# Finer-grained completion signals for the row-index tables, with earlier gathers of the routed blocks and a later transpose inside the second block

A Trainium2 kernel in raw Bass, reviewed for correctness before it was run.

## The reference

~~~python
import numpy as np
import jax
import jax.numpy as jnp
def _softmax(x, axis=-1):
    return jax.nn.softmax(x, axis=axis)
def _gelu(x):
    return jax.nn.gelu(x, approximate=True)
def _silu(x):
    return jax.nn.silu(x)
def _sigmoid(x):
    return jax.nn.sigmoid(x)
def _layernorm(x, axis=-1, eps=1e-05):
    m = jnp.mean(x, axis=axis, keepdims=True)
    v = jnp.var(x, axis=axis, keepdims=True)
    return (x - m) / jnp.sqrt(v + eps)
def _scatter_add(tgt, idx, src, axis=0):
    return tgt.at[idx].add(src)
def _segment_sum(src, seg, n):
    return jax.ops.segment_sum(src, seg, n)
kernel_name = 'mk_adaln_ffn_d1_seqx_r4_1ecc4f'
def setup_inputs(seed: int=0):
    np.random.seed(seed)
    _w = jnp.asarray
    def _rec_inputs():
        import jax
        import jax.numpy as jnp
        _rk = jax.random.key(seed)
        x = 7.22e-05 + 1 * jax.random.normal(jax.random.fold_in(_rk, 1), (8, 256, 1024), jnp.float32)
        _lenS = 256 - jax.random.randint(jax.random.fold_in(_rk, 7), (8,), 0, max(1, 256 // 4) + 1, jnp.int32)
        _lenS2 = 256 - jax.random.randint(jax.random.fold_in(_rk, 8), (8,), 0, max(1, 256 // 4) + 1, jnp.int32)
        itok_B_2_6 = jax.random.randint(jax.random.fold_in(_rk, 11), (8,), 2, 7, jnp.int32)
        return (x, itok_B_2_6)
    x, itok_B_2_6 = _rec_inputs()
    def _L0_cond_setup():
        import jax, jax.numpy as jnp
        import numpy as np
        B, N, H, F = (4, 128, 1024, 2752)
        L, R, RANK = (1, 16, 16)
        SCALE = 0.5
        key = jax.random.key(seed)
        ks = jax.random.split(key, 12)
        nrm = lambda k, shape, fan: jax.random.normal(k, shape, jnp.float32) * fan ** (-0.5)
        inp = {'x': jax.random.normal(ks[0], (B, N, H), jnp.float32), 'W_gate': nrm(ks[1], (F, H), H), 'W_up': nrm(ks[2], (F, H), H), 'W_down': nrm(ks[3], (H, F), F), 'A_gate': nrm(ks[4], (L, R, RANK, H), H), 'B_gate': nrm(ks[5], (L, R, F, RANK), RANK), 'A_up': nrm(ks[6], (L, R, RANK, H), H), 'B_up': nrm(ks[7], (L, R, F, RANK), RANK), 'A_down': nrm(ks[8], (L, R, RANK, F), F), 'B_down': nrm(ks[9], (L, R, H, RANK), RANK), 'lora_indices': jax.random.randint(ks[10], (B,), 0, R), 'layer_idx': 0}
        return inp
    _L0_cond_all = _L0_cond_setup()
    _L0_cond_in = {k: v for k, v in _L0_cond_all.items() if k in ('W_gate', 'W_up', 'W_down', 'A_gate', 'B_gate', 'A_up', 'B_up', 'A_down', 'B_down')}
    del _L0_cond_all
    def _L0_ffn_setup():
        import jax, jax.numpy as jnp
        import numpy as np
        TOP_K = 2
        key = jax.random.key(seed)
        k0, k1, k2 = jax.random.split(key, 3)
        B, S, D, H, E = (4, 512, 1024, 1024, 8)
        sc = 1.0 / np.sqrt(D).astype(np.float32)
        x = jax.random.normal(k0, (B, S, D), dtype=jnp.float32)
        W_gate = jax.random.normal(k1, (D, E), dtype=jnp.float32) * sc
        b_gate = jnp.zeros((E,), dtype=jnp.float32)
        W_e = jax.random.normal(k2, (E, D, H), dtype=jnp.float32) * sc
        b_e = jnp.zeros((E, H), dtype=jnp.float32)
        return {'x': x, 'W_gate': W_gate, 'b_gate': b_gate, 'W_e': W_e, 'b_e': b_e}
    _L0_ffn_all = _L0_ffn_setup()
    _L0_ffn_in = {k: v for k, v in _L0_ffn_all.items() if k in ('W_gate', 'b_gate', 'W_e', 'b_e')}
    del _L0_ffn_all
    return {'x': x, 'itok_B_2_6': itok_B_2_6, 'L0_cond_W_gate': _L0_cond_in['W_gate'], 'L0_cond_W_up': _L0_cond_in['W_up'], 'L0_cond_W_down': _L0_cond_in['W_down'], 'L0_cond_A_gate': _L0_cond_in['A_gate'], 'L0_cond_B_gate': _L0_cond_in['B_gate'], 'L0_cond_A_up': _L0_cond_in['A_up'], 'L0_cond_B_up': _L0_cond_in['B_up'], 'L0_cond_A_down': _L0_cond_in['A_down'], 'L0_cond_B_down': _L0_cond_in['B_down'], 'L0_ffn_W_gate': _L0_ffn_in['W_gate'], 'L0_ffn_b_gate': _L0_ffn_in['b_gate'], 'L0_ffn_W_e': _L0_ffn_in['W_e'], 'L0_ffn_b_e': _L0_ffn_in['b_e']}
def reference(x, itok_B_2_6, L0_cond_W_gate, L0_cond_W_up, L0_cond_W_down, L0_cond_A_gate, L0_cond_B_gate, L0_cond_A_up, L0_cond_B_up, L0_cond_A_down, L0_cond_B_down, L0_ffn_W_gate, L0_ffn_b_gate, L0_ffn_W_e, L0_ffn_b_e):
    import jax
    import jax.numpy as jnp
    def _L0_cond_ref(x, W_gate, W_up, W_down, A_gate, B_gate, A_up, B_up, A_down, B_down, lora_indices, layer_idx):
        import jax, jax.numpy as jnp
        import numpy as np
        B, N, H, F = (4, 128, 1024, 2752)
        L, R, RANK = (1, 16, 16)
        SCALE = 0.5
        def lora_add(base, inp, A, B):
            Ab = A[layer_idx][lora_indices]
            Bb = B[layer_idx][lora_indices]
            t = jnp.einsum('bri,bni->bnr', Ab, inp)
            return base + jnp.einsum('bor,bnr->bno', Bb, t) * SCALE
        gate = lora_add(jnp.einsum('bnh,fh->bnf', x, W_gate), x, A_gate, B_gate)
        up = lora_add(jnp.einsum('bnh,fh->bnf', x, W_up), x, A_up, B_up)
        act = jax.nn.silu(gate) * up
        down = lora_add(jnp.einsum('bnf,hf->bnh', act, W_down), act, A_down, B_down)
        return down
    def _L0_ffn_ref(x, W_gate, b_gate, W_e, b_e):
        import jax, jax.numpy as jnp
        import numpy as np
        TOP_K = 2
        logits = x @ W_gate + b_gate
        _, top_idx = jax.lax.top_k(logits, TOP_K)
        y_all = jax.nn.relu(jnp.einsum('bsd,edh->bseh', x, W_e) + b_e)
        y = jnp.take_along_axis(y_all, top_idx[..., None], axis=2)
        return y.mean(axis=2)
    x = x + _L0_ffn_ref(_L0_cond_ref(x, L0_cond_W_gate, L0_cond_W_up, L0_cond_W_down, L0_cond_A_gate, L0_cond_B_gate, L0_cond_A_up, L0_cond_B_up, L0_cond_A_down, L0_cond_B_down, itok_B_2_6, 0), L0_ffn_W_gate, L0_ffn_b_gate, L0_ffn_W_e, L0_ffn_b_e)
    return x
_drawn_inputs = setup_inputs
def setup_inputs(seed=0):
    import zlib
    import numpy as np
    out = dict(_drawn_inputs(seed))
    spreads = {'L0_ffn_b_gate': (0.0, 0.1), 'L0_ffn_b_e': (0.0, 0.1)}
    factors = {}
    for name, (base, spread) in spreads.items():
        noise = np.random.default_rng([zlib.crc32(name.encode()), seed]).standard_normal(out[name].shape)
        drawn = base * np.exp(spread * noise) if base else spread * noise
        out[name] = jnp.asarray(drawn.astype(out[name].dtype))
    for name, factor in factors.items():
        out[name] = (out[name] * factor).astype(out[name].dtype)
    return out
~~~

## The kernel before

This version passed the check below.

Parts that the change does not touch are left out, as marked.

~~~python
from contextlib import ExitStack
import concourse.bass as bass
from concourse import mybir
F32 = mybir.dt.float32
F32R = mybir.dt.float32r
BF16 = mybir.dt.bfloat16
I32 = mybir.dt.int32
U32 = mybir.dt.uint32
ALU = mybir.AluOpType
ACT = mybir.ActivationFunctionType
AX = mybir.AxisListType
T = 2048
H = 1024
F = 2752
NG = 4
NC = 22
NU = 65
S2 = 43
NE = 8
ET = 12
NB = 41
RW = 3
XAT = [S2 + 4, S2 + 7, S2 + 10, S2 + 13]
EARLY = {(0, 0): S2 + 3, (0, 1): S2 + 5, (0, 2): S2 + 7, (0, 3): S2 + 9, (0, 4): S2 + 15, (0, 5): S2 + 16,
# ... lines 25 to 54 left out
def build(nc, xp, xn, wp, agu, bgu, bdn, itok, wgt, wgb, bg, we, be, cst_f, cst_i, ident_d, ut_d, out):
    pieces = piece_list()
    at = {p: i for i, p in enumerate(pieces)}
    LT = [(12 + t, h, t % 2) for h in range(2) for t in range(4)]
    LT_AT = {(q, h): m for m, (q, h, _) in enumerate(LT)}
    NP = len(pieces)
    ctx = ExitStack()
    with ctx:
        def sb(name, shape, dt):
            return ctx.enter_context(nc.sbuf_tensor(name, shape, dt))
        def sem(name):
            return ctx.enter_context(nc.semaphore(name))
        XO, AO = 0, 8192
        BO = AO + 21 * 1024 + 512
        LO = BO + 2 * 512
        LA = 38 * 32 + 96
        RN = LO + 2 * LA
        R = sb("R", [128, RN], F32R)
        ring = sb("ring", [128, RW * 2048], F32R)
        TT = sb("TT", [96, 3, 512], F32R)
        raw = sb("raw", [128, RW, 1024], F32)
        AB = sb("AB", [128, 2240], F32)
# ... lines 77 to 95 left out
        idx_d = sb("idx_d", [128, 8, 2], U32)
        gidx = sb("gidx", [128, NB], U32)
        sidx = sb("sidx", [128, NB], U32)
        meta = sb("meta", [128, 136], I32)
        msk = sb("msk", [128, 16, 8], BF16)
        oh = sb("oh", [128, 2, 16, 8], BF16)
        posi = sb("posi", [128, 3, 32], U32)
        PS = ctx.enter_context(nc.psum_tensor("PS", [128, 8, 512], F32))
# ... lines 104 to 141 left out
        s_rk = sem("s_rk")
        s_ep, s_er, s_ee = sem("s_ep"), sem("s_er"), sem("s_ee")
        s_ge = [sem("s_ge0"), sem("s_ge1")]
        s_oe, s_pos, s_ob = sem("s_oe"), sem("s_pos"), sem("s_ob")
        s_f, s_f0, s_f1 = sem("s_f"), sem("s_f0"), sem("s_f1")
        s_oh, s_pm, s_meta = sem("s_oh"), sem("s_pm"), sem("s_meta")
        s_bias, s_zc, s_ba = sem("s_bias"), sem("s_zc"), sem("s_ba")
        s_gd = [sem(f"s_gd{i}") for i in range(3)]
        s_tp, s_tc, s_tlo = sem("s_tp"), sem("s_tc"), sem("s_tlo")
        s_blk, s_zr, s_sc = sem("s_blk"), sem("s_zr"), sem("s_sc")
        y_d = nc.dram_tensor("y_scratch", (T, H), F32).ap()
        tok1 = cf[:, 0:16]
# ... lines 154 to 159 left out
        cB = ci[:, 0:22]
        cD = ci[:, 22:24]
        block = ctx.enter_context(nc.Block())
        def logit_unit(o):
            return 2 * (o // 3)
        @block.sync
        def _(sp):
            def load(i):
                kind, a, b = pieces[i]
                if i >= RW:
                    sp.wait_ge(s_lo, i - RW + 1)
                if kind == "x":
                    src = xp[a * 4 + b]
                elif kind == "w":
                    src = wp[b]
                else:
                    src = we[a, b]
                sp.dma_start(raw[:, i % RW, :], src).then_inc(s_raw[i % RW], 16)
            def wb_before(n):
                g, s = divmod(n, 16)
                if s < 2:
                    return "w", g, 55 + s
                return "w", g + 1, logit_unit(4 * (s - 2) + 3) + 7
            def load_wb(n):
                if n >= 2:
                    sp.wait_ge(s_lm, 4 * (n - 1))
                sp.dma_start(ytp[:, (n % 2) * 512:(n % 2) * 512 + 512],
                             wgb[n % 16].partition_broadcast(128)).then_inc(s_wb[n % 2], 16)
            def load_bias(ex):
                if ex < 2:
                    sp.wait_ge(s_ee, 2)
                    sp.wait_ge(s_ll, 2 * NG)
                    sp.wait_ge(s_bl, 26 * NG)
                else:
                    sp.wait_ge(s_meta, 1)
                    sp.wait_ge(s_ba, sp.value_load(meta[0:1, 3 * NB + ex - 2:3 * NB + ex - 1], min_val=1, max_val=NB + 1))
                if ex:
                    sp.wait_ge(s_bias, 16 * ex)
                sp.dma_start(AB[:, (ex % 2) * 1024:(ex % 2) * 1024 + 1024],
                             be[ex].partition_broadcast(128)).then_inc(s_bias, 16)
            sp.dma_start(raw[:, 0, 0:512], wp[0][:, 0:512]).then_inc(s_w0, 16)
            load(1)
            sp.dma_start(raw[:, 0, 512:1024], wp[0][:, 512:1024]).then_inc(s_raw[0], 16)
            sp.dma_start(lorai[:, :], itok.partition_broadcast(128)).then_inc(s_c, 16)
            sp.dma_start(ci[:, :], cst_i).then_inc(s_c, 16)
            load(2)
            for dst, src in ((ident[:, :], ident_d), (ut[:, :], ut_d), (cf[:, :], cst_f), (wg_s[:, :, :], wgt),
                             (bg_s[:, :], bg.partition_broadcast(128))):
                sp.dma_start(dst, src).then_inc(s_cb, 16)
            wb = {}
            for n in range(48):
                wb.setdefault(at[wb_before(n)], []).append(n)
            for i in range(RW, len(pieces)):
                for n in wb.get(i, ()):
                    load_wb(n)
                if i in (at["e", 1, 0], at["e", 1, 2]):
                    load_bias(pieces[i][2] // 2)
                if pieces[i][0] == "e" and pieces[i][1] >= 2 and pieces[i][2] == 3:
                    load_bias(pieces[i][1])
                load(i)
        pool = Jobs()
# ... lines 221 to 255 left out
            e.dma_start(out[g * 512:(g + 1) * 512, :], xn[g * 512:(g + 1) * 512, :]).then_inc(s_x0, 16)
            if g == 0:
                e.dma_start(out[T:T + 128, :], xn[0:128, :]).then_inc(s_x0, 16)
        for g in range(NG):
            pool.add(g * NU - 30, gather_a, g)
            for i in range(26):
                n = g * 26 + i
                p2 = n - 2
                pool.add(b_use(p2 // 26, p2 % 26) - 6 if n >= 2 else -20, gather_b, g, i)
            pool.add(g * NU + 10, lambda e, g=g: (e.wait_ge(s_pe, g * NU + 6), copy_x(e, g)))
            pool.add(g * NU + NU - 11, store_y, g, 0, 0, 4)
            if g < NG - 1:
                pool.add(g * NU + NU - 0.5, store_y, g, 1, 0, 4)
            else:
                for t in range(4):
                    pool.add(g * NU + NU - 0.5, store_y, g, 1, t, t + 1)
        flat = ybuf[:, :, :].rearrange("p a n -> p (a n)")
        RT = flat[:, 0:672]
        OR = flat[:, 672:2720].bitcast(BF16).rearrange("p (q r) -> p q r", r=128)
        OB = flat[:, 2720:2720 + 32 * NB].bitcast(BF16).rearrange("p (s t a b) -> p s t a b", s=2, t=16, a=2)
        def block_hots(e):
            for s in range(2):
                e.wait_ge(s_pos, s + 1)
                e.tensor_tensor(OB[:, s, :, 1], OB[:, s, :, 0], tok1[:, 0:1].rearrange("p (t b) -> p t b", b=1)
                                .to_broadcast([128, 16, NB]), ALU.mult).then_inc(s_ob, 1)
                e.wait_ge(s_ob, 2 * s + 1)
                e.tensor_tensor(OB[:, s, :, 0], OB[:, s, :, 0], thr.rearrange("p (t b) -> p t b", b=1)
                                .to_broadcast([128, 16, NB]), ALU.mult).then_inc(s_ob, 1)
        def gather_y(e, b):
            if b < 2:
                e.wait_ge(s_ee, 2)
                e.wait_ge(s_act, NG * NC)
                e.wait_ge(s_yst, 16 * 2 * (NG - 1))
                e.indirect_dma_start(out=early_y(b), out_offset=None, in_=y_d[0:128 * ET, :],
                                     in_offset=ioa(gidx[:, b:b + 1])).then_inc(s_ge[b], 16)
                return
            if b == 2:
                e.wait_ge(s_pm, 2)
            if b >= 5:
                e.wait_ge(s_tp, b - 2)
            e.indirect_dma_start(out=ybuf[:, b % 3, :], out_offset=None, in_=y_d,
                                 in_offset=ioa(gidx[:, b:b + 1])).then_inc(s_gd[b % 3], 16)
        def early_y(b):
            return sbuf2[:, 2 * b:2 * b + 2, :].rearrange("p a n -> p (a n)")
        pool.add(unit_down(NG - 1, 0, 5), lambda e: (gather_y(e, 0), gather_y(e, 1)))
        def y_lo(e, b):
            e.wait_ge(s_tc, b + 1)
            e.tensor_tensor(ring_t(b % 2, 1), ytp[:, :], ring_t(b % 2, 0), ALU.subtract).then_inc(s_tlo, 1)
        def add_bias(e, b):
            side, ready = 0, 16
            if b >= 2:
                side = e.value_load(meta[0:1, b:b + 1], min_val=0, max_val=1)
                ready = e.value_load(meta[0:1, 2 * NB + b:2 * NB + b + 1], min_val=16, max_val=16 * NE)
            e.wait_ge(s_zc, b + 1)
            e.wait_ge(s_bias, ready)
            z = sbuf2[:, 2 * (b % 2):2 * (b % 2) + 2, :].rearrange("p a n -> p (a n)")
            e.tensor_tensor(z, z, AB[:, bass.ds(e.snap(side * 1024), 1024)] if b >= 2 else AB[:, 0:1024], ALU.add).then_inc(s_ba, 1)
        def scatter(e, b):
            e.wait_ge(s_zr, b + 1)
            if b:
                e.wait_ge(s_sc, 16 * b)
            else:
                e.wait_ge(s_x0, 16 * (NG + 1))
            e.indirect_dma_start(out=out, out_offset=ioa(sidx[:, b:b + 1]),
                                 in_=sbuf2[:, 2 * (b % 2):2 * (b % 2) + 2, :].rearrange("p a n -> p (a n)"),
                                 in_offset=None, compute_op=ALU.add).then_inc(s_sc, 16)
        act = Jobs()
        dve = Jobs()
        def arrived(e, i):
            e.wait_ge(s_raw[i % RW], 16 * (i // RW + 1))
        def piece_dst(i, part):
            kind, a, b = pieces[i]
            if kind == "x":
                o = XO + part * 4096 + b * 1024
                return R[:, o:o + 1024]
            if kind == "e":
                return s_w_t(a, b, part)
            return ring_t(a * NU + b, part)
        def early_after(e, k):
            j = 8 * e + k - 4
            return unit_down(NG - 1, 1, j) if j >= 0 else unit_up(NG - 1, NC - 1)
        def split_hi(e, i):
            kind, a, b = pieces[i]
            if i == 0:
                e.wait_ge(s_w0, 16)
                e.activation(ring_t(0, 0)[:, 0:512], raw[:, 0, 0:512], ACT.Copy).then_inc(s_w0h, 1)
                return
            if i == 1:
                arrived(e, 1)
                e.activation(piece_dst(1, 0), raw[:, 1, :], ACT.Copy).then_inc(s_w0h, 1)
# ... lines 346 to 485 left out
        def best(e, q, t, n):
            e.wait_ge(s_L, n)
            for r in range(q, q + t):
                m = e.max(mx[:, r, :], Lg[:, r, :])
            m.then_inc(s_L, 1)
            e.wait_ge(s_L, n + 1)
# ... lines 492 to 567 left out
        def blk_hi(e, b):
# ... lines 569 to 575 left out
            if b >= 2:
                e.wait_ge(s_blk, b)
            tp = PS[:, 2 * (b % 2):2 * (b % 2) + 2, :].rearrange("p a n -> p (a n)")
            e.wait_ge(s_tlo, b)
            e.activation(ytp[:, :], tp, ACT.Copy)
            e.activation(ring_t(b % 2, 0), tp, ACT.Copy).then_inc(s_tc, 1)
        def blk_out(e, b):
            e.wait_ge(s_blk, b + 2)
            if b >= 2:
                e.wait_ge(s_sc, 16 * (b - 1))
            z = PS[:, 4 + 2 * (b % 2):6 + 2 * (b % 2), :]
            y = sbuf2[:, 2 * (b % 2):2 * (b % 2) + 2, :]
            e.activation(y, z, ACT.Copy).then_inc(s_zc, 1)
            e.wait_ge(s_ba, b + 2)
            e.activation(y, y, ACT.Relu, scale=0.5).then_inc(s_zr, 1)
        def blocks_in_use(e):
            e.wait_ge(s_meta, 1)
            return e.value_load(meta[0:1, 3 * NB + 7:3 * NB + 8], min_val=32, max_val=NB)
        def when(e, used, b, fn, *args):
            if b < 32:
                fn(*args)
            elif b < NB:
                with e.If(used > b):
                    fn(*args)
        @block.gpsimd
        def _(e):
            e.memset(R[:, LO:LO + LA].bitcast(F32), 0.0).then_inc(s_init, 1)
            e.memset(R[:, LO + LA:RN].bitcast(F32), 0.0).then_inc(s_ba, 1)
            pool.run(e)
            block_hots(e)
            y_lo(e, 1)
            add_bias(e, 0)
            scatter(e, 0)
            for b in range(2, 4):
                gather_y(e, b)
            used = blocks_in_use(e)
            for b in range(1, NB):
                when(e, used, b + 1, y_lo, e, b + 1)
                when(e, used, b + 3, gather_y, e, b + 3)
                when(e, used, b, add_bias, e, b)
                when(e, used, b, scatter, e, b)
            e.wait_ge(s_sc, e.value_load(meta[0:1, 3 * NB + 6:3 * NB + 7], min_val=16 * 32, max_val=16 * NB))
        @block.scalar
        def _(e):
            act.run(e)
            blk_hi(e, 0)
            blk_hi(e, 1)
            blk_out(e, 0)
            used = blocks_in_use(e)
            for b in range(2, NB):
                when(e, used, b, blk_hi, e, b)
                if b:
                    when(e, used, b - 1, blk_out, e, b - 1)
            when(e, used, NB - 1, blk_out, e, NB - 1)
        def linker(e, n):
            n = [n]
            def link(ins):
                n[0] += 1
                ins.then_inc(s_v, 1)
                e.wait_ge(s_v, n[0])
            return link
        def adapter_rows(e):
            link = linker(e, 0)
            e.wait_ge(s_c, 32)
            link(e.tensor_copy(loraf[:, :], lorai[:, :]))
            link(e.scalar_tensor_tensor(out=idx_a[:, :], in0=loraf[:, :], scalar=128.0,
                                        in1=ci[:, 24:25].to_broadcast([128, 8]), op0=ALU.mult, op1=ALU.add))
            l3 = loraf[:, :].rearrange("p (b o) -> p b o", o=1)
            link(e.scalar_tensor_tensor(out=idx_b[:, :, :], in0=l3.to_broadcast([128, 8, NC]), scalar=352.0,
                                        in1=cB.rearrange("p (o c) -> p o c", o=1).to_broadcast([128, 8, NC]),
                                        op0=ALU.mult, op1=ALU.add))
            e.scalar_tensor_tensor(out=idx_d[:, :, :], in0=l3.to_broadcast([128, 8, 2]), scalar=32.0,
                                   in1=cD.rearrange("p (o c) -> p o c", o=1).to_broadcast([128, 8, 2]),
                                   op0=ALU.mult, op1=ALU.add).then_inc(s_idx, 3)
        dve.add(-5.435, adapter_rows)
        e_or = AB[:, 1024:1792].bitcast(BF16).rearrange("p (t r) -> p t r", r=128)
        e_ob = AB[:, 1792:1816].bitcast(BF16).rearrange("p (t a b) -> p t a b", t=ET, a=2)
        e_before = AB[:, 1820:1834]
        e_rank = AB[:, 1834:1846]
        e_pm = AB[:, 1846:1860]
        short = loraf[:, 0:1]
        def rows_of(e, link, pm_a, pm_b, pm, lo, hi):
            n = hi - lo
            link(e.tensor_copy(pm[:, 0:n], pm_a))
            link(e.tensor_tensor(pm[:, 0:n], pm[:, 0:n], pm_b, ALU.add))
            e.tensor_scalar(gidx[:, lo:hi], pm[:, 0:n], -1.0, 0.0, ALU.add, ALU.max)
            link(e.tensor_scalar(pm[:, n:2 * n], pm[:, 0:n], 0.0, dump, ALU.is_equal, ALU.mult))
            link(e.scalar_tensor_tensor(out=sidx[:, lo:hi], in0=pm[:, 0:n], scalar=-1.0, in1=pm[:, n:2 * n],
                                        op0=ALU.add, op1=ALU.add))
        def early_hots(e):
            link = linker(e, 3)
            e.wait_ge(s_ll, 2 * NG)
            e.wait_ge(s_ep, 1)
            link(e.memset(e_before, 0.0))
            for t in range(ET):
                link(e.tensor_tensor(e_before[:, t + 1:t + 2], e_before[:, t:t + 1], PS[:, 5, t:t + 1], ALU.add))
            link(e.tensor_scalar(short, e_before[:, ET:ET + 1], -1.0, 256.0, ALU.mult, ALU.add))
            link(e.tensor_scalar(short, short, 0.0, None, ALU.max))
            link(e.tensor_tensor(e_rank, e_before[:, 0:ET], PS[:, 5, 16:16 + ET], ALU.add))
            link(e.scalar_tensor_tensor(out=e_rank, in0=msk[:, 0:ET, 0], scalar=-4096.0, in1=e_rank,
                                        op0=ALU.mult, op1=ALU.add))
            with nc.allow_low_precision(reason="whole numbers under 2^13"):
                link(e.tensor_scalar(posi[:, 0, 0:ET], e_rank, 4096.0, None, ALU.add))
            e.tensor_scalar(posi[:, 1, 0:ET], posi[:, 0, 0:ET], 7, None, ALU.logical_shift_right)
            link(e.tensor_scalar(posi[:, 2, 0:ET], posi[:, 0, 0:ET], 127, None, ALU.bitwise_and))
            for a in range(2):
                link(e.tensor_tensor(e_ob[:, :, a], io_b[:, 0:2].rearrange("p (o b) -> p o b", o=1).to_broadcast([128, ET, 2]),
                                     posi[:, 1, 0:ET].rearrange("p (t o) -> p t o", o=1).to_broadcast([128, ET, 2]),
                                     ALU.is_equal))
            e.tensor_tensor(e_ob[:, :, 0], e_ob[:, :, 0],
                            thr[:, 0:ET].rearrange("p (t b) -> p t b", b=1).to_broadcast([128, ET, 2]), ALU.mult)
            link(e.tensor_tensor(e_ob[:, :, 1], e_ob[:, :, 1],
                                 tok1[:, 0:1].rearrange("p (t b) -> p t b", b=1).to_broadcast([128, ET, 2]), ALU.mult))
            e.tensor_tensor(e_or, io128.rearrange("p (o r) -> p o r", o=1).to_broadcast([128, ET, 128]),
                            posi[:, 2, 0:ET].rearrange("p (t o) -> p t o", o=1).to_broadcast([128, ET, 128]),
                            ALU.is_equal).then_inc(s_ee, 1)
        E_LINKS = 3 + 1 + ET + 5 + 1 + 2 + 1
        def early_rows(e):
            e.wait_ge(s_ep, 2)
            rows_of(e, linker(e, E_LINKS), PS[:, 5, 32:34], PS[:, 5, 34:36], e_pm, 0, 2)
            e.tensor_copy(e_pm[:, 4:5], e_pm[:, 0:1]).then_inc(s_ee, 1)
        dve.add(unit_down(NG - 1, 0, 1) + 0.62, early_hots)
        dve.add(unit_down(NG - 1, 0, 4) + 0.62, early_rows)
        @block.vector
        def _(e):
            dve.run(e)
            link = linker(e, E_LINKS + 4)
            def bc(ap, shape):
                return ap.to_broadcast(shape)
            e.wait_ge(s_f0, 1)
            e.tensor_tensor(ring_t(0, 1)[:, 0:512], PS[:, 6, :], ring_t(0, 0)[:, 0:512], ALU.subtract).then_inc(s_f1, 1)
            e.wait_ge(s_tc, 1)
            e.tensor_tensor(ring_t(0, 1)[:, 512:1024], PS[:, 7, :], ring_t(0, 0)[:, 512:1024],
                            ALU.subtract).then_inc(s_tlo, 1)
            e.wait_ge(s_rk, 1)
            e.wait_ge(s_yst, 16 * (2 * NG - 1))
            e.wait_ge(s_y0, 16)
            rk = PS[:, 0, 0:136].rearrange("p (t e) -> p t e", e=8)
            cmp1 = RT[:, 256:384].rearrange("p (e j) -> p e j", j=16)
            cmp2 = RT[:, 256:384].rearrange("p (e j) -> p e j", j=8)
            nb = RT[:, 660:668]
            cb, cbx = RT[:, 392:400], RT[:, 400:408]
            n_e = RT[:, 384:392]
            e.tensor_copy(n_e[:, 1:8], rk[:, 16, 1:8])
            link(e.tensor_tensor(n_e[:, 0:1], rk[:, 16, 0:1], short, ALU.add))
            link(e.tensor_tensor(cmp1, bc(n_e.rearrange("p (e o) -> p e o", o=1), [128, 8, 16]),
                                 bc(thr.rearrange("p (o j) -> p o j", o=1), [128, 8, 16]), ALU.is_gt))
            link(e.tensor_reduce(nb, cmp1, AX.X, ALU.add))
            link(e.tensor_tensor(cmp2, bc(nb.rearrange("p (o j) -> p o j", o=1), [128, 16, 8]),
                                 tri.rearrange("p (e j) -> p e j", j=8), ALU.mult))
            link(e.tensor_reduce(RT[:, 392:408], cmp2, AX.X, ALU.add))
            R2 = RT[:, 408:536].rearrange("p (t e) -> p t e", e=8)
            link(e.scalar_tensor_tensor(out=R2, in0=bc(cbx.rearrange("p (o e) -> p o e", o=1), [128, 16, 8]),
                                        scalar=128.0, in1=rk[:, 0:16, :], op0=ALU.mult, op1=ALU.add))
            link(e.tensor_scalar(R2[:, ET:16, 0], R2[:, ET:16, 0], short, None, ALU.add))
            at_row = RT[:, 0:256].rearrange("p (s t e) -> p s t e", s=2, e=8)
            link(e.tensor_tensor(at_row, oh[:, :, :, :], bc(R2.rearrange("p (o t) e -> p o t e", o=1), [128, 2, 16, 8]),
                                 ALU.mult))
            with nc.allow_low_precision(reason="whole numbers under 2^13"):
                link(e.tensor_reduce(posi[:, 0, :].rearrange("p (s t) -> p s t", s=2), at_row, AX.X, ALU.add))
            e.tensor_scalar(posi[:, 1, :], posi[:, 0, :], 7, None, ALU.logical_shift_right)
            link(e.tensor_scalar(posi[:, 2, :], posi[:, 0, :], 127, None, ALU.bitwise_and))
            for q in range(0, 32, 8):
                if q == 0:
                    e.wait_ge(s_y1, 48)
                if q % 16 == 0:
                    e.tensor_tensor(OB[:, q // 16, :, 0], bc(io_b.rearrange("p (o b) -> p o b", o=1), [128, 16, NB]),
                                    bc(posi[:, 1, q:q + 16].rearrange("p (t o) -> p t o", o=1), [128, 16, NB]),
                                    ALU.is_equal).then_inc(s_pos, 1)
                e.tensor_tensor(OR[:, q:q + 8, :], bc(io128.rearrange("p (o r) -> p o r", o=1), [128, 8, 128]),
                                bc(posi[:, 2, q:q + 8].rearrange("p (q o) -> p q o", o=1), [128, 8, 128]),
                                ALU.is_equal).then_inc(s_oh, 1)
            eb = RT[:, 536:577]
            cm2 = RT[:, 0:8 * NB].rearrange("p (b e) -> p b e", e=8)
            link(e.tensor_tensor(cm2, bc(io_b.rearrange("p (b o) -> p b o", o=1), [128, NB, 8]),
                                 bc(cb.rearrange("p (o e) -> p o e", o=1), [128, NB, 8]), ALU.is_ge))
            link(e.tensor_reduce(eb, cm2, AX.X, ALU.add))
            link(e.tensor_scalar(eb, eb, 7.0, None, ALU.min))
            link(e.tensor_copy(meta[:, 2 * NB:3 * NB], eb))
            link(e.tensor_scalar(meta[:, 0:NB], meta[:, 2 * NB:3 * NB], 1, None, ALU.bitwise_and))
            link(e.tensor_scalar(meta[:, 2 * NB:3 * NB], eb, 16.0, 16.0, ALU.mult, ALU.add))
            link(e.tensor_scalar(meta[:, NB:2 * NB], eb, 8.0, float(NP - 56), ALU.mult, ALU.add))
            link(e.tensor_scalar(meta[:, 3 * NB + 6:3 * NB + 7], cb[:, 7:8], 16.0, None, ALU.mult))
            link(e.tensor_copy(meta[:, 3 * NB + 7:3 * NB + 8], cb[:, 7:8]))
            e.tensor_scalar(meta[:, 3 * NB:3 * NB + 6], cb[:, 0:6], 1.0, None, ALU.add).then_inc(s_meta, 1)
            e.wait_ge(s_rk, 2)
            rows_of(e, link, PS[:, 1, 2:NB], PS[:, 1, NB + 2:2 * NB], RT[:, 577:655], 2, NB)
            e.tensor_copy(RT[:, 656:657], RT[:, 577:578]).then_inc(s_pm, 2)
            for ex in range(1, NE):
                if ex >= 2:
                    e.wait_ge(s_blk, e.value_load(meta[0:1, 3 * NB + ex - 2:3 * NB + ex - 1], min_val=1, max_val=NB + 1))
                for k in range(8):
                    if (ex, k) in EARLY:
                        continue
                    i = at[("e", ex, k)]
                    arrived(e, i)
                    link(e.tensor_copy(s_w_t(ex, k, 0), raw[:, i % RW, :]))
                    e.tensor_tensor(s_w_t(ex, k, 1), raw[:, i % RW, :], s_w_t(ex, k, 0), ALU.subtract).then_inc(s_lo, 1)
        @block.tensor
        def _(e):
            def mm3(out_, hi, lo, whi, wlo, start, stop=False):
                e.matmul(out_, hi, whi, start=start, stop=False)
                e.matmul(out_, hi, wlo, start=False, stop=False)
                return e.matmul(out_, lo, whi, start=False, stop=stop)
            def lora_in(g):
                e.wait_ge(s_ll, 2 * g + 2)
                for b in range(2):
                    for k in range(8):
                        for part in range(2):
                            m = e.matmul(PS[:, 2, b * 256:(b + 1) * 256], a_t(b)[:, k * 64:k * 64 + 128],
                                         x_t(part, k)[:, b * 256:(b + 1) * 256], start=(k == 0 and part == 0),
                                         stop=(k == 7 and part == 1))
                m.then_inc(s_t, 1)
            def lora_out(g, c, bank, q, last):
                n = g * 26 + c
                e.wait_ge(s_bl, n + 1)
                e.wait_ge(s_tl, 3 * g + 2)
                for b in range(2):
# ... lines 794 to 826 left out
                    if q == 0:
                        lora_in(g)
                    else:
                        lora_out(g, 0, 0, 0, True).then_inc(s_pe, 1)
                        lora_out(g, 0, 1, 1, True).then_inc(s_pe, 1)
                else:
                    lora_out(g, c, bank, q, True).then_inc(s_pe, 1)
            def lora_down_in(g, c):
                e.wait_ge(s_act, g * NC + c + 1)
                if c == 0 and g:
                    e.wait_ge(s_ya, 4 * g)
                for part in range(2 if c < NC - 1 else 1):
                    for b in range(2):
                        m = e.matmul(PS[:, 4, b * 256:(b + 1) * 256], a_t(b)[:, (16 + c) * 32:(16 + c) * 32 + 128],
                                     act_t(c, part)[:, b * 256:(b + 1) * 256],
                                     start=(c == 0 and part == 0 and b == 0), stop=(c == NC - 1),
                                     skip_group_check=True)
                if c == NC - 1:
                    m.then_inc(s_t, 1)
            def down(g, h, j):
                n = unit_down(g, h, j)
                e.wait_ge(s_lo, at[("w", g, n - g * NU)] + 1)
                e.wait_ge(s_act, g * NC + 2 * j + 2 if h == 0 else g * NC + NC)
                if j == 0 and h == 0:
                    e.wait_ge(s_a, g * NC + NC - 1)
                if j == 0 and h == 1:
                    e.wait_ge(s_tl, 3 * g + 3)
                    if g:
                        e.wait_ge(s_lm, 64 * g)
                    if g == NG - 1:
                        e.wait_ge(s_ee, 2)
                w = [ring_t(n, 0), ring_t(n, 1)]
                def part(tt, cc):
                    c = 2 * j + cc
                    o = PS[:, 4 * h + tt, :]
                    ts = slice(tt * 128, (tt + 1) * 128)
                    whi, wlo = (x[:, cc * 512:(cc + 1) * 512] for x in w)
                    if c < NC - 1:
                        return mm3(o, act_t(c, 0)[:, ts], act_t(c, 1)[:, ts], whi, wlo, start=(c == 0))
                    e.matmul(o, act_t(c, 0)[:, ts], whi, start=False, stop=False)
                    return e.matmul(o, act_t(c, 0)[:, ts], wlo, start=False, stop=False)
                if j < 10:
                    for cc in range(2):
                        for tt in range(4):
                            if j == 0 and h == 0 and cc == 0 and tt == 2:
                                e.wait_ge(s_u21, g + 1)
                            m = part(tt, cc)
                    m.then_inc(s_pe, 1)
                    return
                e.wait_ge(s_tl, 3 * g + 3)
                e.wait_ge(s_bl, g * 26 + NC + 2 * h + 2)
                for tt in range(4):
                    if g == NG - 1 and h == 1:
                        if tt >= 2:
                            logit_turn(LT_AT[10 + tt, 1])
                        if tt >= 3:
                            logit_sum(LT_AT[9 + tt, 1])
                    part(tt, 0)
                    part(tt, 1)
                    nb_ = g * 26 + NC + 2 * h + tt // 2
                    e.matmul(PS[:, 4 * h + tt, :], TT[:, 2, tt * 128:(tt + 1) * 128], b_t(nb_ % 2),
# ... lines 888 to 910 left out
            for g in range(NG):
# ... lines 912 to 917 left out
                for h in range(2):
                    for j in range(11):
# ... lines 920 to 927 left out
                        if g == NG - 1 and h == 0 and j == 4:
                            e.wait_ge(s_ee, 1)
                            for t in range(ET):
                                m = e.matmul(PS[:, 5, 32:36], e_or[:, t, :], e_ob[:, t].rearrange("p a b -> p (a b)"),
# ... lines 932 to 944 left out
            def turn(b):
# ... lines 946 to 953 left out
                for k in range(8):
                    m = e.transpose(PS[:, bank + k // 4, (k % 4) * 128:(k % 4 + 1) * 128],
                                    src[:, k * 128:(k + 1) * 128], ident[:, :])
                    if b == 0 and k == 0:
                        m.then_inc(s_blk, 1)
                    if b == 0 and k == 3:
                        m.then_inc(s_f, 1)
# ... lines 961 to 978 left out
                                 start=(q == 0), stop=(q == 31))
                m.then_inc(s_rk, 1)
            def one(b):
                if b >= 2:
                    side = e.value_load(meta[0:1, b:b + 1], min_val=0, max_val=1)
                    ready = e.value_load(meta[0:1, NB + b:NB + b + 1], min_val=NP - 56, max_val=NP)
                    off = e.snap(side * 16384)
                else:
                    off, ready = 0, at["e", 0, 7] + 1
                if b == 0:
                    e.wait_ge(s_f1, 1)
                else:
                    e.wait_ge(s_tc, b + 1)
                    e.wait_ge(s_tlo, b + 1)
                e.wait_ge(s_lo, ready)
                if b >= 2:
                    e.wait_ge(s_zc, b - 1)
                def products(ks):
                    for k in ks:
                        kk = slice(k * 128, (k + 1) * 128)
                        hi, lo = ring_t(b % 2, 0)[:, kk], ring_t(b % 2, 1)[:, kk]
                        for n in range(2):
                            o = PS[:, 4 + 2 * (b % 2) + n, :]
                            w0 = k * 2048 + n * 512
                            if b < 2:
                                w = [R[:, w0 + p * 1024:w0 + p * 1024 + 512] for p in range(2)]
                            else:
                                w = [R[:, bass.ds(off + (w0 + p * 1024), 512)] for p in range(2)]
                            m = mm3(o, hi, lo, w[0], w[1], start=(k == 0), stop=(k == 7))
                    return m
                products(range(4))
                if b < 31:
                    turn(b + 1)
                if b == 0:
                    e.wait_ge(s_tlo, 1)
                products(range(4, 8)).then_inc(s_blk, 1)
            turn(0)
            ranks()
            one(0)
            table()
            one(1)
            used = blocks_in_use(e)
            for b in range(2, NB):
                if b >= 31:
                    when(e, used, b + 1, turn, b + 1)
                when(e, used, b, one, b)
def tables():
    import numpy as np
    p = np.arange(128)
    cf = np.zeros((128, 352), np.float32)
    cf[:, 0:16] = 128 * np.arange(16) + p[:, None] + 1
    cf[:, 16:24] = np.arange(8)
    cf[:, 64:80] = 128 * np.arange(16)
    e = np.arange(8)
    cf[:, 80:144] = (e[None, :] <= e[:, None]).reshape(-1)
    cf[:, 144:208] = (e[None, :] < e[:, None]).reshape(-1)
    cf[:, 208:336] = np.arange(128)
    cf[:, 336] = 2049 + p
    ci = np.zeros((128, 32), np.float32)
    ci[:, 0:22] = ((p % 16) * 22)[:, None] + np.arange(22)
    ci[:, 22:24] = ((p % 16) * 2)[:, None] + np.arange(2)
    ci[:, 24] = p
    ut = np.concatenate([(p[:, None] < p[None, :]), np.ones((128, 128), bool)], 1)
    return cf, ci, np.eye(128, dtype=np.float32), ut
def kernel(**inputs):
    import ml_dtypes
# ... lines 1045 to 1048 left out
    A = {k: np.asarray(v) for k, v in inputs.items()}
# ... lines 1050 to 1064 left out
    adt = adt.reshape(16, 16, 22, 128).transpose(0, 3, 2, 1).reshape(16, 128, 352)
    at_ = np.concatenate([agu, adt], 2).reshape(2048, 608)
    bgt, but, bdt = (A["L0_cond_B_" + n][0].transpose(0, 2, 1) for n in ("gate", "up", "down"))
    z = np.zeros((16, 16, 64), np.float32)
# ... lines 1069 to 1076 left out
    arrays = {
        "xp": xp, "xn": x, "wp": wp, "agu": at_, "bgu": bgu, "bdn": bdn,
        "itok": A["itok_B_2_6"], "wgt": wgt, "wgb": wgb, "bg": A["L0_ffn_b_gate"], "we": we, "be": A["L0_ffn_b_e"],
        "cst_f": cf, "cst_i": ci, "ident": ident, "ut": ut.astype(ml_dtypes.bfloat16),
# ... lines 1081 to 1083 left out
    args = [nc.dram_tensor(f"in_{k}", v.shape, mb.dt.from_np(v.dtype), kind="ExternalInput").ap()
            for k, v in arrays.items()]
    out = nc.dram_tensor("out_0", (T + 128, H), mb.dt.float32, kind="ExternalOutput").ap()
# ... lines 1087 to 1090 left out
~~~

## The change

The change lets the first routed gathers start as soon as their row indices exist. `rows_of` now signals once when `gidx` is written and again when `sidx` is written, so the trailing `tensor_copy` instructions that only carried a semaphore go away. The Pool queue issues `gather_y(2)` and `gather_y(3)` around the first bias addition, and only `scatter` of block 2 waits for the late `sidx`. In `one(1)` the transpose of block 2 moves from after four to after six of the eight contraction chunks, giving its gather more time to land.

~~~diff
--- before.py
+++ after.py
@@ -186,9 +186,9 @@
                 sp.dma_start(ytp[:, (n % 2) * 512:(n % 2) * 512 + 512],
                              wgb[n % 16].partition_broadcast(128)).then_inc(s_wb[n % 2], 16)
             def load_bias(ex):
                 if ex < 2:
-                    sp.wait_ge(s_ee, 2)
+                    sp.wait_ge(s_ee, 3)
                     sp.wait_ge(s_ll, 2 * NG)
                     sp.wait_ge(s_bl, 26 * NG)
                 else:
                     sp.wait_ge(s_meta, 1)
@@ -282,16 +282,16 @@
                 e.tensor_tensor(OB[:, s, :, 0], OB[:, s, :, 0], thr.rearrange("p (t b) -> p t b", b=1)
                                 .to_broadcast([128, 16, NB]), ALU.mult).then_inc(s_ob, 1)
         def gather_y(e, b):
             if b < 2:
-                e.wait_ge(s_ee, 2)
+                e.wait_ge(s_ee, 3)
                 e.wait_ge(s_act, NG * NC)
                 e.wait_ge(s_yst, 16 * 2 * (NG - 1))
                 e.indirect_dma_start(out=early_y(b), out_offset=None, in_=y_d[0:128 * ET, :],
                                      in_offset=ioa(gidx[:, b:b + 1])).then_inc(s_ge[b], 16)
                 return
             if b == 2:
-                e.wait_ge(s_pm, 2)
+                e.wait_ge(s_pm, 1)
             if b >= 5:
                 e.wait_ge(s_tp, b - 2)
             e.indirect_dma_start(out=ybuf[:, b % 3, :], out_offset=None, in_=y_d,
                                  in_offset=ioa(gidx[:, b:b + 1])).then_inc(s_gd[b % 3], 16)
@@ -311,8 +311,10 @@
             z = sbuf2[:, 2 * (b % 2):2 * (b % 2) + 2, :].rearrange("p a n -> p (a n)")
             e.tensor_tensor(z, z, AB[:, bass.ds(e.snap(side * 1024), 1024)] if b >= 2 else AB[:, 0:1024], ALU.add).then_inc(s_ba, 1)
         def scatter(e, b):
             e.wait_ge(s_zr, b + 1)
+            if b == 2:
+                e.wait_ge(s_pm, 2)
             if b:
                 e.wait_ge(s_sc, 16 * b)
             else:
                 e.wait_ge(s_x0, 16 * (NG + 1))
@@ -603,12 +605,12 @@
             e.memset(R[:, LO + LA:RN].bitcast(F32), 0.0).then_inc(s_ba, 1)
             pool.run(e)
             block_hots(e)
             y_lo(e, 1)
+            gather_y(e, 2)
             add_bias(e, 0)
+            gather_y(e, 3)
             scatter(e, 0)
-            for b in range(2, 4):
-                gather_y(e, b)
             used = blocks_in_use(e)
             for b in range(1, NB):
                 when(e, used, b + 1, y_lo, e, b + 1)
                 when(e, used, b + 3, gather_y, e, b + 3)
@@ -653,16 +655,16 @@
         e_before = AB[:, 1820:1834]
         e_rank = AB[:, 1834:1846]
         e_pm = AB[:, 1846:1860]
         short = loraf[:, 0:1]
-        def rows_of(e, link, pm_a, pm_b, pm, lo, hi):
+        def rows_of(e, link, pm_a, pm_b, pm, lo, hi, done):
             n = hi - lo
             link(e.tensor_copy(pm[:, 0:n], pm_a))
             link(e.tensor_tensor(pm[:, 0:n], pm[:, 0:n], pm_b, ALU.add))
-            e.tensor_scalar(gidx[:, lo:hi], pm[:, 0:n], -1.0, 0.0, ALU.add, ALU.max)
+            e.tensor_scalar(gidx[:, lo:hi], pm[:, 0:n], -1.0, 0.0, ALU.add, ALU.max).then_inc(done, 1)
             link(e.tensor_scalar(pm[:, n:2 * n], pm[:, 0:n], 0.0, dump, ALU.is_equal, ALU.mult))
-            link(e.scalar_tensor_tensor(out=sidx[:, lo:hi], in0=pm[:, 0:n], scalar=-1.0, in1=pm[:, n:2 * n],
-                                        op0=ALU.add, op1=ALU.add))
+            e.scalar_tensor_tensor(out=sidx[:, lo:hi], in0=pm[:, 0:n], scalar=-1.0, in1=pm[:, n:2 * n],
+                                   op0=ALU.add, op1=ALU.add).then_inc(done, 1)
         def early_hots(e):
             link = linker(e, 3)
             e.wait_ge(s_ll, 2 * NG)
             e.wait_ge(s_ep, 1)
@@ -691,16 +693,15 @@
                             ALU.is_equal).then_inc(s_ee, 1)
         E_LINKS = 3 + 1 + ET + 5 + 1 + 2 + 1
         def early_rows(e):
             e.wait_ge(s_ep, 2)
-            rows_of(e, linker(e, E_LINKS), PS[:, 5, 32:34], PS[:, 5, 34:36], e_pm, 0, 2)
-            e.tensor_copy(e_pm[:, 4:5], e_pm[:, 0:1]).then_inc(s_ee, 1)
+            rows_of(e, linker(e, E_LINKS), PS[:, 5, 32:34], PS[:, 5, 34:36], e_pm, 0, 2, s_ee)
         dve.add(unit_down(NG - 1, 0, 1) + 0.62, early_hots)
         dve.add(unit_down(NG - 1, 0, 4) + 0.62, early_rows)
         @block.vector
         def _(e):
             dve.run(e)
-            link = linker(e, E_LINKS + 4)
+            link = linker(e, E_LINKS + 3)
             def bc(ap, shape):
                 return ap.to_broadcast(shape)
             e.wait_ge(s_f0, 1)
             e.tensor_tensor(ring_t(0, 1)[:, 0:512], PS[:, 6, :], ring_t(0, 0)[:, 0:512], ALU.subtract).then_inc(s_f1, 1)
@@ -758,10 +759,9 @@
             link(e.tensor_scalar(meta[:, 3 * NB + 6:3 * NB + 7], cb[:, 7:8], 16.0, None, ALU.mult))
             link(e.tensor_copy(meta[:, 3 * NB + 7:3 * NB + 8], cb[:, 7:8]))
             e.tensor_scalar(meta[:, 3 * NB:3 * NB + 6], cb[:, 0:6], 1.0, None, ALU.add).then_inc(s_meta, 1)
             e.wait_ge(s_rk, 2)
-            rows_of(e, link, PS[:, 1, 2:NB], PS[:, 1, NB + 2:2 * NB], RT[:, 577:655], 2, NB)
-            e.tensor_copy(RT[:, 656:657], RT[:, 577:578]).then_inc(s_pm, 2)
+            rows_of(e, link, PS[:, 1, 2:NB], PS[:, 1, NB + 2:2 * NB], RT[:, 577:655], 2, NB, s_pm)
             for ex in range(1, NE):
                 if ex >= 2:
                     e.wait_ge(s_blk, e.value_load(meta[0:1, 3 * NB + ex - 2:3 * NB + ex - 1], min_val=1, max_val=NB + 1))
                 for k in range(8):
@@ -853,9 +853,9 @@
                     e.wait_ge(s_tl, 3 * g + 3)
                     if g:
                         e.wait_ge(s_lm, 64 * g)
                     if g == NG - 1:
-                        e.wait_ge(s_ee, 2)
+                        e.wait_ge(s_ee, 3)
                 w = [ring_t(n, 0), ring_t(n, 1)]
                 def part(tt, cc):
                     c = 2 * j + cc
                     o = PS[:, 4 * h + tt, :]
@@ -1005,14 +1005,15 @@
                             else:
                                 w = [R[:, bass.ds(off + (w0 + p * 1024), 512)] for p in range(2)]
                             m = mm3(o, hi, lo, w[0], w[1], start=(k == 0), stop=(k == 7))
                     return m
-                products(range(4))
+                at_ = 4 if b != 1 else 6
+                products(range(at_))
                 if b < 31:
                     turn(b + 1)
                 if b == 0:
                     e.wait_ge(s_tlo, 1)
-                products(range(4, 8)).then_inc(s_blk, 1)
+                products(range(at_, 8)).then_inc(s_blk, 1)
             turn(0)
             ranks()
             one(0)
             table()
~~~

## The check

The check is the build for the chip, then a run in the instruction-level simulator with its race detector on. The run must end, and the outputs must be finite and agree with the reference within bounds. The ways it can end:

A. it passes
B. a data race: two accesses to the same memory (SBUF, PSUM or DRAM) that nothing orders, a PSUM bank conflict among them
C. a semaphore race: a wait that different increments can meet, or an increment or clear that is not ordered with a wait and can change what the wait sees
D. deadlock or hang: instructions wait on each other for ever, whether the build finds the cycle, the simulator stops, or the run times out
E. NaN or inf turns up in an output or on the way
F. wrong values: finite, but they differ from the reference by more than the check allows
G. a read of memory that was never written or still holds another tile's data, or an access out of bounds
H. the build refuses the kernel: no space, an operand or instruction that the hardware rules do not allow, or a check of the builder such as low-precision accumulation
I. the chip stops the program with an error

## The review, before the run

**Early signal, `s_ee`.** The increments are `early_hots` 1, `gidx` 2 and `sidx` 3. PE's `wait_ge(s_ee, 1)` can only be met by `e_or`, because `early_rows` first waits for `s_ep` 2, which comes from PE after that wait. The visible waits for 2 have become 3.
- `load_bias(1)` overwrites AB 1024:2048, which holds `e_pm`. The third increment is the completion of the last reader of `e_pm`, so this is safe.
- `down` reuses bank 5 after its readers have finished.
- `sidx[:, 0:2]` for scatters 0 and 1 is covered by Pool's own wait for 3 in `gather_y(0)`.

**`s_v` counts.** `rows_of` now has three links: the copy, the add and the `is_equal`. `E_LINKS` matches `early_hots` (1 + ET + 5 + 1 + 2 + 1, on top of 3). The later linker starts at `E_LINKS + 3`. The unlinked `sidx` write reads only linked operands.

**`s_pm` counts.** `gidx` gives 1 and `sidx` gives 2, in the order of one engine. `gather_y(2)` waits for 1 and reads only `gidx`. `scatter(2)` waits for 2 and so covers `sidx[:, 2:]`. These tables are ordered.

**What else `s_pm` protected.** `gather_y(b)` writes `ybuf[:, b % 3, :]`, and the routing scratch lies in the same buffer. `RT` is `flat[:, 0:672]`, `OR` is 672:2720, and `OB` runs from 2720 to 4032. A row of `y_d` has 1024 elements, so slot 0 is flat 0:1024, slot 1 is 1024:2048 and slot 2 is 2048:3072.
- `gather_y(2)` fills slot 2, which holds parts of `OR` and `OB`. PE's `table()` has read them before `s_rk` 2, and DVE waits for that before `rows_of`. Safe.
- `gather_y(4)` fills slot 1, which holds only `OR`. Safe.
- `gather_y(3)` fills slot 0, which holds all of `RT`. The second `rows_of` uses `RT[:, 577:655]` as `pm`: sums at 577:616, dump terms at 616:655.

After the `gidx` instruction raises `s_pm` to 1, DVE still runs two instructions on that range. One is `tensor_scalar(pm[:, n:2 * n], pm[:, 0:n], ...)`, which reads 577:616 and writes 616:655. The other is the `sidx` `scalar_tensor_tensor`, which reads both halves.

Pool's path to `gather_y(3)` is `gather_y(2)` (`s_pm` 1), `add_bias(0)`, then the DMA. `gather_y(3)` has no wait of its own, since only `b < 2`, `b == 2` and `b >= 5` wait.
- `add_bias(0)` waits for `s_zc` 1, which follows `s_blk` 2, the end of PE's `one(0)`. That precedes `table()` and so precedes `rows_of`.
- Its other wait, `s_bias` 16, comes from a load issued in the early phase.

Neither wait depends on the two DVE instructions. The `wait_ge(s_pm, 2)` sits in `scatter(2)`, well after this DMA. In the old code one wait for `s_pm` 2 before `gather_y(2)` covered both gathers. Now only the time taken by the bias add separates the DMA write from the DVE reads and write of the same bytes. In practice DVE probably finishes first, so values would likely come out right, but nothing orders the two accesses.

**Deadlock.** `gather_y(2)` now stands before `add_bias(0)`. It needs `table()` and DVE's `rows_of`. Those need `one(0)`, `block_hots` and the early splits, and none waits for `s_ba`, `s_zr` or `s_sc`. ACT stalls in `blk_out(0)`, but `blk_hi(1)` has already run. No cycle found.

**`one(1)`.** Chunks 0–5 then 6–7 still cover all eight, with `start` at k = 0 and `stop` at k = 7. `turn(2)` uses banks apart from the accumulators in 6 and 7. Safe.

**Numerics and build.** The arithmetic is unchanged, and no new operand forms or allocations appear.

**Least trusted place.** `gather_y(3)` into slot 0 against the `pm` scratch in `RT`. Moving `pm` out of `ybuf`, or waiting for `s_pm` 2 before `gather_y(3)`, would cure it.

Chances: A 7%, B 86%, C 2%, D 2%, E 0.5%, F 1%, G 0.5%, H 0.5%, I 0.5%.

Forecast: B

## The result

The version failed with a data race.

~~~text
RaceCondition: Single-core race (core 0)
WRITE(ybuf) without proper synchronization with prior op READ(ybuf) which is DVE instruction #1105, but this WRITE is only synchronized with DVE instructions through #1103. The current op is SDMA packets on SWDGE queue 0 (qPoolDynamic) engines 0,1,2,3,4,5,6,7,8,9,10,11,12,13,14,15 (#219 on engine 0).
Prior Instruction I-7606 : DVE TensorScalarPtr wait:S[s_v]>=50 out=[dt.uint32@sidx_set+2:[[41, 128], [1, 39]]] in=[dt.float32@ybuf_set+577:[[4096, 128], [1, 39]], -1, dt.float32@ybuf_set+616:[[4096, 128], [1, 39]]] op0=AluOpType.add reverse0=False op1=AluOpType.add reverse1=False apply_transpose=False is_tensor_scalar_addr=False is_scalar_tensor_tensor=True is_tensor_tensor_scan=False negate_second_output=False  update:S[s_pm]++1
Current Instruction I-1701 :  PL DMACopy out=[dt.float32@ybuf_set:[[4096, 128], [1, 1024]]] in=[dt.float32@y_scratch_set:[[1024, 2048], [1, 1024]], dt.uint32@gidx_set+3:[[41, 128], [1, 1]], R[Pool_last_index_1699]] queue=qPoolDynamic mode=Copy oob_is_err=True cce_op=AluOpType.bypass single_packet=False ant_dge_precooked=False  update:S[s_gd0]+=16
~~~

## The repair

A later version passed the same check. Against the failing version:

~~~diff
--- before.py
+++ after.py
@@ -283,20 +283,20 @@
                                 .to_broadcast([128, 16, NB]), ALU.mult).then_inc(s_ob, 1)
         def gather_y(e, b):
             if b < 2:
                 e.wait_ge(s_ee, 3)
                 e.wait_ge(s_act, NG * NC)
                 e.wait_ge(s_yst, 16 * 2 * (NG - 1))
                 e.indirect_dma_start(out=early_y(b), out_offset=None, in_=y_d[0:128 * ET, :],
                                      in_offset=ioa(gidx[:, b:b + 1])).then_inc(s_ge[b], 16)
                 return
-            if b == 2:
-                e.wait_ge(s_pm, 1)
+            if b in (2, 3):
+                e.wait_ge(s_pm, b - 1)
             if b >= 5:
                 e.wait_ge(s_tp, b - 2)
             e.indirect_dma_start(out=ybuf[:, b % 3, :], out_offset=None, in_=y_d,
                                  in_offset=ioa(gidx[:, b:b + 1])).then_inc(s_gd[b % 3], 16)
         def early_y(b):
             return sbuf2[:, 2 * b:2 * b + 2, :].rearrange("p a n -> p (a n)")
         pool.add(unit_down(NG - 1, 0, 5), lambda e: (gather_y(e, 0), gather_y(e, 1)))
         def y_lo(e, b):
             e.wait_ge(s_tc, b + 1)
@@ -306,20 +306,18 @@
             if b >= 2:
                 side = e.value_load(meta[0:1, b:b + 1], min_val=0, max_val=1)
                 ready = e.value_load(meta[0:1, 2 * NB + b:2 * NB + b + 1], min_val=16, max_val=16 * NE)
             e.wait_ge(s_zc, b + 1)
             e.wait_ge(s_bias, ready)
             z = sbuf2[:, 2 * (b % 2):2 * (b % 2) + 2, :].rearrange("p a n -> p (a n)")
             e.tensor_tensor(z, z, AB[:, bass.ds(e.snap(side * 1024), 1024)] if b >= 2 else AB[:, 0:1024], ALU.add).then_inc(s_ba, 1)
         def scatter(e, b):
             e.wait_ge(s_zr, b + 1)
-            if b == 2:
-                e.wait_ge(s_pm, 2)
             if b:
                 e.wait_ge(s_sc, 16 * b)
             else:
                 e.wait_ge(s_x0, 16 * (NG + 1))
             e.indirect_dma_start(out=out, out_offset=ioa(sidx[:, b:b + 1]),
                                  in_=sbuf2[:, 2 * (b % 2):2 * (b % 2) + 2, :].rearrange("p a n -> p (a n)"),
                                  in_offset=None, compute_op=ALU.add).then_inc(s_sc, 16)
         act = Jobs()
         dve = Jobs()
~~~

## Which parts matter

Each of these was run through the same check:

- only the part of the repair at lines 292 to 293 (from `if b == 2:`) of the failing version: passed the check
- only the part of the repair at lines 315 to 316 (from `if b == 2:`) of the failing version: failed with a data race, as before

## Why

**The fault.** `gather_y(e, 3)` overwrites bytes that the Vector engine may still be reading, because it rests on a signal that now arrives two instructions too early.

The second `rows_of` call uses `RT[:, 577:655]` as scratch, and `RT` is `flat[:, 0:672]` of `ybuf`. With n = 41 − 2 = 39, the row sums lie at 577:616 and the dump terms at 616:655. `gather_y` writes `ybuf[:, b % 3, :]`, so block 3 goes to slot 0, which is flat 0:1024 and contains both ranges.

In the old version one wait for `s_pm` 2 stood in front of `gather_y(2)`. It was met only by a `tensor_copy` issued after the whole of `rows_of`. Pool is in order, so that wait covered `gather_y(3)` too.

The change raises `s_pm` to 1 at the `gidx` instruction. Vector then still has two instructions to run on the scratch:
- The `ALU.is_equal` one reads 577:616 and writes 616:655.
- The `sidx` one reads both ranges.

Pool's path to the write is `gather_y(2)` (`s_pm` 1), `add_bias(0)`, `gather_y(3)`. `add_bias(0)` waits for `s_zc` 1 and `s_bias` 16. The first comes from ACT after the end of `one(0)`, which stands before `table()` on PE; the second follows a load issued in the early phase. Neither depends on those two instructions. The wait for `s_pm` 2 stands in `scatter` of block 2, later on Pool.

**The message matches this.**
- The write uses `gidx_set+3`, starts at `ybuf_set` offset 0 for 1024 elements, and updates `s_gd0`: it is `gather_y(3)`.
- The prior read takes `ybuf_set+577` and `+616`, 39 elements each, writes `sidx_set+2` and updates `s_pm`: it is the last instruction of the second `rows_of`.
- Its wait, `s_v` ≥ 50, also counts out. `E_LINKS` is 3 + 1 + 12 + 5 + 1 + 2 + 1 = 25, and the linker starts at 28. Nineteen links precede `rows_of`, and its three bring the count to 50.
- The write is ordered only through Vector #1103, while the read is #1105. That fits `gidx`, `is_equal` and `sidx` as three consecutive instructions, with `s_pm` 1 given by the first.

**The repair.** The active lines are `if b in (2, 3):` and `e.wait_ge(s_pm, b - 1)`. `gather_y(2)` still starts at 1, and `gather_y(3)` now waits for 2. The second increment is on the `sidx` instruction, which itself waits for the `is_equal` one, so every use of the scratch has ended before the DMA is issued. This part alone passed. It is a real ordering, not a way of silencing the check.

Removing the wait from `scatter` is a tidy-up. Alone it failed with a data race as before. With the repair that wait is redundant, because `gather_y(3)` precedes `scatter` of block 2 on Pool and already waits for 2.

The `s_ee` counts, the new linker start and the later `turn(2)` in `one(1)` stay in the passing version, so curing the failure did not require changing them.

**Not settled.** The message names one read. The runs do not show whether the detector would also report the `is_equal` instruction's read and write of the same bytes. Nor do they show whether the values would have come out wrong. Moving `pm` to memory that no gather fills before Pool's wait for `s_pm` 2 would be another candidate; slots 1 and 2 are no such place, since `gather_y(4)` and `gather_y(2)` also come before `scatter` of block 2. It was not run.

## On a chip

Harm is possible but unlikely in usual timing: if the gathered rows landed before the last Vector instruction read the scratch, `sidx` for blocks 2 onward could be built from `y` data and the scatters could go to wrong rows; a late `is_equal` write could also land on the gathered rows of block 3. The Trainium skill's "DMA: Bandwidth & Descriptors" gives a Pool-issued DMA about 1 µs to its first byte, and a bias addition comes before it, so two 39-element Vector instructions would normally finish first. Nothing in the code guarantees that, and no run on a chip is shown.

## The review in hindsight

The review named the cause and the letter. The deciding step was to ask "What else `s_pm` protected" after the index tables themselves had proved ordered. Mapping `RT`, `OR` and `OB` onto the three slots of `ybuf` then put `pm` at 577:655 inside slot 0.

It also closed the escape route. It checked whether either wait in `add_bias(0)` could order the last two Vector instructions, and traced `s_zc` 1 back to the end of `one(0)`, which stands before `table()`. The addresses, the `gidx` column and the reading instruction in the tool's message all agree with it. One of its two suggested cures, "waiting for `s_pm` 2 before `gather_y(3)`", is the part of the repair that passed alone.

Its remark that Vector "probably finishes first" is an estimate that no run tests. It was rightly kept apart from the question of order.

## What to carry to other kernels

When a completion signal is split or moved earlier, list everything the old signal covered: not only the result it announces, but also the scratch its producer was still reading and every later instruction on the waiting queue that relied on the same wait. Here `gidx` was ready at the first signal, but the scratch it came from shared a buffer with a later gather's destination. Put the later wait in front of the first instruction that overwrites the scratch; a wait placed further down the same queue does nothing for it.
